# A change to a kernel

A Trainium2 kernel in raw Bass. Each change is traced through the code before it is run; then its result is given, and at the end why.

## The inputs

The reference program's inputs, by name, type and shape:

~~~text
x: float32 [32, 64, 256]
ctx_1024: float32 [32, 1601, 256]
L0_xattn_Wq: float32 [256, 256]
L0_xattn_Wk: float32 [256, 256]
L0_xattn_Wv: float32 [256, 256]
L0_attn_Wq: float32 [256, 64]
L0_attn_Wk: float32 [256, 64]
L0_attn_Wv: float32 [256, 256]
L0_ffn_w1: float32 [1024, 256]
L0_ffn_conv_w: float32 [1024, 1, 3]
L0_ffn_conv_b: float32 [1024]
L0_ffn_w2: float32 [256, 1024]
L1_xattn_W_kv: float32 [256, 512]
L1_xattn_W_q: float32 [256, 256]
L1_xattn_W_proj: float32 [256, 256]
L1_xattn_b_proj: float32 [256]
L1_attn_Wq: float32 [16, 16, 16]
L1_attn_Wk: float32 [16, 16, 16]
L1_attn_Wv: float32 [16, 16, 16]
L1_attn_W_O: float32 [256, 256]
L1_ffn_router_w: float32 [8, 256]
L1_ffn_gate_w: float32 [8, 1024, 256]
L1_ffn_up_w: float32 [8, 1024, 256]
L1_ffn_down_w: float32 [8, 256, 1024]
~~~

## The kernel

This version passes the check below. Parts that the changes do not touch are left out, as marked.

~~~python
from contextlib import ExitStack
import concourse.bass as bass
from concourse import mybir
ALU = mybir.AluOpType
ACT = mybir.ActivationFunctionType
F32 = mybir.dt.float32
F32R = mybir.dt.float32r
I32 = mybir.dt.int32
BF16 = mybir.dt.bfloat16
AX = mybir.AxisListType.X
P = 128
B, S, D = 32, 64, 256
# ... lines 13 to 18 left out
HEADS, HD = 16, 16
PAIRS = HEADS // 2
HPT = P // HD
HID = 1024
# ... lines 23 to 26 left out
TPC = CHUNK // P
# ... lines 28 to 38 left out
VW = HD + 1
# ... lines 40 to 54 left out
QUARTERS = 4
HPQ = HEADS // QUARTERS
WEIGHTS = dict(sq=64, sk=64, sv=D, cq=D, hq=P, hk=P, hv=P, router=EXPERTS)
# ... lines 58 to 62 left out
class Tally:
# ... lines 64 to 66 left out
    def up(self, n=1):
        self.done += n
        return self.now()
    def now(self, less=0):
        fixed = self.base + self.done - less
        return fixed if self.trip is None else self.trip * self.rate + fixed
# ... lines 73 to 78 left out
def build(nc, io, out):
    ctx = ExitStack()
    with ctx:
# ... lines 82 to 86 left out
        ident = sb("ident", [P, P])
# ... lines 88 to 96 left out
        xnT = sb("xnT", [P, KT, P])
# ... lines 98 to 105 left out
        cat = sb("cat", [P, D])
# ... lines 107 to 109 left out
        wo = sb("wo", [P, 4, D])
# ... lines 111 to 154 left out
        vals = sb_b("vals", [P, 2, KEY_TILES * HEADS * VW + HD])
# ... lines 156 to 164 left out
        sideB = sb_b("sideB", [P, 3584])
# ... lines 166 to 194 left out
        def bank(n, width=512, rows=slice(0, P), at=0):
            return PS[rows, 512 * n + at:512 * n + at + width]
# ... lines 197 to 201 left out
        att = cat[:, :]
# ... lines 203 to 207 left out
        s_s = work[:, 0, 512:640]
        p_s = work[:, 0, 640:768]
        pT_s = work[:, 0, 768:896]
        hs = ctxNf[:, 0:HT * CHUNK].rearrange("p (j t) -> p j t", j=HT)
        hq = hq_buf[:, :].bitcast(BF16).rearrange("p (j t) -> p j t", j=HT)
        xq = [big[:, 2176 + 128 * n:2304 + 128 * n].bitcast(BF16) for n in range(TPC)]
        xn_f = [big[:, 2688 + 256 * n:2944 + 256 * n] for n in range(TPC)]
        xqT = big[:, 128:640].bitcast(BF16).rearrange("p (k t) -> p k t", k=KT)
        diag = big[:, 640:1152].rearrange("p (k t) -> p k t", k=TPC)
        rowscale = big[:, 1152:1664]
        hpad = [work[:, 0, 600 * n:600 * n + BPC * (S + 2)].rearrange("p (b t) -> p b t", b=BPC) for n in range(3)]
        hacc = [work[:, 1, 512 * n:512 * n + 512] for n in range(2)]
        hmax = big[:, 1664:2176]
        qT = sideB[:, 0:256].rearrange("p (k t) -> p k t", k=KT)
        sqT = sideB[:, 256:512].rearrange("p (k t) -> p k t", k=KT)
# ... lines 223 to 229 stand in the diff
        def vals_of(n, t):
            all_of = vals[:, n, 0:KEY_TILES * HEADS * VW].rearrange("p (t h d) -> p t h d", h=HEADS, d=VW)
            return all_of[:, t, :, :]
        s4_max = small[:, 40:44]
        s4_nmax = [small[:, 44 + 4 * n:48 + 4 * n] for n in range(2)]
        s4_sum = [small[:, 52 + 4 * n:56 + 4 * n] for n in range(2)]
        s4_inv = [small[:, 60 + 4 * n:64 + 4 * n] for n in range(2)]
        logits, rp, ro1, ro2, rc = (rt[:, P * n:P * n + P].rearrange("p (t e) -> p t e", e=EXPERTS) for n in range(5))
        def unit_parts(m):
            gate, up = (m[:, KT * UJ * P * n:KT * UJ * P * (n + 1)].rearrange("p (k h) -> p k h", k=KT) for n in range(2))
            return gate, up, m[:, 2 * KT * UJ * P:UW].rearrange("p (j n) -> p j n", j=UJ)
        S_ = {n: sem(n) for n in """
            first_in weights_in consts_ready ctxT_in ctxN_in ctxB_in wkv_in out_stored
            vec_step pool_step ln_var ln_rstd xn_ready xn_ps xnT_ready xs_ready xs_ps xsT_ready
            fold_ps fold_ready tern_sum tern_ps
            qk_ps qk_ready scores_ps nmax_ready probsA_ready pT_ps pT_ready av_ps att_ready attT_ps attT_ready outA_ps x_done
            qkv_ps qkv_ready ss_ps snmax_ready sp_ready spT_ps spT_ready so_ps
            xq_ready xqT_ps xqT_ready diag_ready rows_ps rows_ready h_ps h_scaled conv_mid conv_done silu_done odd_scaled
# ... lines 248 to 254 stand in the diff
            g_ps u_ps silu_g_ready hidden_ready h_hi_ready h_lo_ready down_ps eo_ready added
            """.split()}
        s = type("Sems", (), S_)
        block = ctx.enter_context(nc.Block())
        NCONST = 22
        raw = ctxNf
        wqT_raw, wkT_raw, wv_raw = (raw[:, 512 * n:512 * n + 512].rearrange("p (k n) -> p k n", k=KT) for n in range(3))
        w1_raw = work[:, 0, 0:KT * HID]
        w2_raw = work[:, 1, 0:HT * D]
        first_loads = [
            (wqT_raw, io["w_xqT"]), (wkT_raw, io["w_xkT"]), (wv_raw, io["w_xv"]),
            (x[:, :, :], io["x"]), (w1_raw, io["w1T"]), (w2_raw, io["w2T"])]
        loads = [(w[n][:, :, :], io["w_" + n]) for n in WEIGHTS] + [
            (wo[:, :, :], io["w_o"]), (bias_p[:, :], io["b_p"]), (convw[:, :, :], io["conv_w"]), (convb[:, :], io["conv_b"])]
        FIRST_IN = 16 * len(first_loads)
# ... lines 270 to 275 left out
        def _(sp):
# ... lines 277 to 293 left out
            for h in range(HEADS):
                g, j = divmod(h, 4)
                sp.dma_start(w_cp4[32 * j:32 * j + HD, g, :], io["w_cp"][h % HPT * HD:h % HPT * HD + HD, h // HPT, :]).then_inc(s.cp_in, 16)
            for a in range(KT):
# ... lines 298 to 300 left out
                if not a:
                    sp.wait_ge(s.x_done, XDONE_F)
# ... lines 303 to 312 left out
            sp.wait_ge(s.x_done, XDONE_B)
# ... lines 314 to 343 left out
        def _(g):
            step = Tally(A=2, F=1, B=2)
            var = Tally(A=2, F=TPC, B=2)
            g.memset(ident[:, :], 0.0).then_inc(s.consts_ready, 1)
# ... lines 348 to 358 left out
            g.affine_select(out=ident[:, :], in_=ident[:, :], compare_op=ALU.not_equal, fill=1.0, base=0,
                            pattern=[[-1, P]], channel_multiplier=1).then_inc(s.consts_ready, 1)
            g.affine_select(out=head_of[:, :], in_=head_of[:, :], compare_op=ALU.is_ge, fill=0.0, base=0,
                            pattern=[[-HD, HPT]], channel_multiplier=1).then_inc(s.consts_ready, 1)
# ... lines 363 to 365 left out
            g.affine_select(out=head_of[:, :], in_=head_of[:, :], compare_op=ALU.is_ge, fill=0.0, base=HD - 1,
                            pattern=[[HD, HPT]], channel_multiplier=-1).then_inc(s.consts_ready, 1)
# ... lines 368 to 373 left out
            for j in range(4):
                g.affine_select(out=spread[:, j, :], in_=spread[:, j, :], compare_op=ALU.not_equal, fill=1.0, base=-(32 * j + HD),
# ... lines 376 to 383 left out
            def rsqrt(mv=mv, rstd=rstd):
                g.wait_ge(s.ln_var, var.up())
                g.tensor_tensor(rstd[:, 0:1], mv[:, 1:2], eps[:, :], ALU.add).then_inc(s.pool_step, 1)
                g.wait_ge(s.pool_step, step.up())
                g.tensor_tensor(rstd[:, 1:2], rstd[:, 0:1], neghalf[:, :], ALU.pow).then_inc(s.ln_rstd, 1)
            def rsqrt_tiles(mv, rstd, tiles):
                g.wait_ge(s.ln_var, var.up(tiles))
                g.tensor_tensor(rstd[:, 0, :], mv[:, :, 1], eps[:, 0:1].broadcast_to([P, tiles]), ALU.add).then_inc(s.pool_step, 1)
                g.wait_ge(s.pool_step, step.up())
                g.tensor_tensor(rstd[:, 1, :], rstd[:, 0, :], neghalf[:, 0:1].broadcast_to([P, tiles]), ALU.pow).then_inc(s.ln_rstd, 1)
            def enter(phase, i, first=0):
                for t in (step, var):
                    t.enter(phase, i, first)
            def leave(phase, n, first=0):
                for t in (step, var):
# ... lines 399 to 401 left out
            with g.Fori(1, TILES - 1) as i:
                enter("A", i, 1)
                rsqrt(mv_s, rstd_s)
                rsqrt()
            leave("A", TILES - 2, 1)
            rsqrt(mv_s, rstd_s)
            rsqrt(mv_s, rstd_s)
            hsc = Tally(F=HT)
            rows = Tally(F=2)
            with g.Fori(0, CHUNKS) as c:
                enter("F", c)
                hsc.enter("F", c)
                rows.enter("F", c)
# ... lines 415 to 425 left out
            leave("F", CHUNKS)
            qb = Tally(B=1)
            sqk = Tally(B=3)
            s4p = Tally(B=QUARTERS)
# ... lines 430 to 439 left out
            def split_ctx(part):
                a, half = divmod(part, CTX_PARTS)
                cols = slice(half * (NKP // CTX_PARTS), (half + 1) * (NKP // CTX_PARTS))
# ... lines 443 to 449 left out
            def split_queries():
# ... lines 451 to 453 left out
                g.wait_ge(s.q_lo_ready, qb.now())
            def spread_keys(q):
                a, h = divmod(q * HPQ, HPT)
                if q >= 2:
                    g.wait_ge(s.s4_ps, s4p.up())
                g.tensor_tensor(skbd[q % 2], skT[:, a, None, :].broadcast_to([P, HPQ, P]),
                                head_of[:, h:h + HPQ, None].broadcast_to([P, HPQ, P]), ALU.mult).then_inc(s.skbd_ready, 1)
            def pool_pair(first, last):
                if not first:
                    g.wait_ge(s.sc_ps, scp.now())
# ... lines 464 to 470 left out
                if not first:
                    g.wait_ge(s.sqkv_ready, sqk.up(3))
# ... lines 473 to 480 left out
                if not last:
# ... lines 482 to 488 left out
                    g.wait_ge(s.sc_ps, scp.now() + KEY_TILES)
# ... lines 490 to 511 left out
            g.wait_ge(s.sqkv_ready, sqk.up(3))
            for q in range(QUARTERS):
# ... lines 514 to 543 left out
        def _(act):
            names = dict(xn_ps=dict(A=1, B=2, M=TPC), xs_ps=dict(A=1), qk_ps=dict(A=1), nmax=dict(A=1), attT=dict(A=1), qkv=dict(A=1),
                         snmax=dict(A=1), spT=dict(A=1),
                         xqT=dict(F=TPC), rows=dict(F=2), conv=dict(F=HT),
                         proj=dict(B=2 * len(PIECES)), sc=dict(B=2 * KEY_TILES), pv=dict(B=2),
                         qB=dict(B=1), sqkv=dict(B=1), s4=dict(B=QUARTERS), p4T=dict(B=QUARTERS), qbd=dict(B=2),
                         ctx=dict(B=2 * KT * 16), qmul=dict(B=1), k_lo=dict(B=2 * len(K_PIECES)))
# ... lines 551 to 557 left out
            def copy_xnT(at=0):
                act.wait_ge(s.xn_ps, T["xn_ps"].up())
                act.copy(xnT[:, :, :].rearrange("p k t -> p (k t)"), bank(at, 256)).then_inc(s.xnT_ready, 1)
            act.wait_ge(s.consts_ready, NCONST)
            act.copy(identb[:, :], ident[:, :]).then_inc(s.consts_ready, 1)
            act.wait_ge(s.fold_ps, 1)
            act.copy(fold[:, :, :].rearrange("p k n -> p (k n)"), bank(0)).then_inc(s.fold_ready, 1)
            act.wait_ge(s.fold_ps, 2)
            act.copy(vout[:, :, :].rearrange("p k n -> p (k n)"), bank(1)).then_inc(s.fold_ready, 1)
            def copy_qkT():
                act.wait_ge(s.qk_ps, T["qk_ps"].up())
                act.copy(qkT.rearrange("p k t -> p (k t)"), bank(0, 256, at=256)).then_inc(s.qk_ready, 1)
            def copy_xsT():
                act.wait_ge(s.xs_ps, T["xs_ps"].up())
                act.copy(xsT.rearrange("p k t -> p (k t)"), bank(1, 256)).then_inc(s.xsT_ready, 1)
            def copy_qkv():
                act.wait_ge(s.qkv_ps, T["qkv"].up())
                act.copy(qk_s, bank(1, 256, slice(0, 64), 256)).then_inc(s.qkv_ready, 1)
                act.copy(v_s, bank(2, 256)).then_inc(s.qkv_ready, 1)
# ... lines 577 to 580 left out
            def copy_pT_s():
                act.wait_ge(s.spT_ps, T["spT"].up())
                act.copy(pT_s, bank(1, P)).then_inc(s.spT_ready, 1)
            def act_pair_a(first, last):
# ... lines 585 to 599 left out
                act.copy(attT[:, :, :].rearrange("p k t -> p (k t)"), bank(5, 256)).then_inc(s.attT_ready, 1)
# ... lines 601 to 603 left out
            with act.Fori(1, TILES - 1) as i:
                enter("A", i, 1)
                act_pair_a(False, False)
            leave("A", TILES - 2, 1)
# ... lines 608 to 612 left out
            with act.Fori(0, CHUNKS) as c:
                enter("F", c)
                for k in range(TPC):
                    act.wait_ge(s.xqT_ps, T["xqT"].up())
                    act.copy(xqT[:, :, k * P:k * P + P], bank((0, 4)[k % 2], P).bitcast(BF16).rearrange("p (k t) -> p k t", k=KT))\
                       .then_inc(s.xqT_ready, 1)
                act.wait_ge(s.rows_ps, T["rows"].up())
                act.copy(rowscale, bank(1)).then_inc(s.rows_ready, 1)
# ... lines 621 to 624 left out
                act.copy(rowscale, bank(5)).then_inc(s.rows_ready, 1)
            leave("F", CHUNKS)
            def evac(piece, n):
# ... lines 628 to 631 left out
                if kind == "k":
                    c, width = PROJ_CHUNKS[b]
                    p = pieces_evac[0] - 1
                    if p >= 2:
                        act.wait_ge(s.k_lo_ready, T["k_lo"].now() + p - 1)
                    act.copy(k_raw[p % 2][:, 0:width], bank(at, width)).then_inc(s.k_raw_ready, 1)
                    act.copy(k_hi[:, n, a, c:c + width], bank(at, width)).then_inc(s.k_hi_ready, 1)
                elif b - a == 2:
                    act.copy(vals_of(n, slice(a, b))[:, :, :, 0:HD], bank(at).rearrange("p (t h d) -> p t h d", h=HEADS, d=HD)).then_inc(s.v_ready, 1)
                else:
                    act.copy(vals_of(n, a)[0:LAST_KEYS, :, 0:HD], bank(at, D, slice(0, LAST_KEYS)).rearrange("p (h d) -> p h d", d=HD)).then_inc(s.v_ready, 1)
            def round_ctx(part):
                a, half = divmod(part, CTX_PARTS)
                cols = slice(half * (NKP // CTX_PARTS), (half + 1) * (NKP // CTX_PARTS))
                if half == 0:
                    act.wait_ge(s.ctxB_in, T["ctx"].up(16))
                act.copy(ctx_hi[:, a, cols], ctx_raw[:, cols]).then_inc(s.ctx_hi_ready, 1)
            pieces_evac = [0]
            def finish(g):
                if g == 2:
                    copy_xnT(7)
                if g == 3:
# ... lines 654 to 660 stand in the diff
                    for k in range(HPQ):
                        act.activation(s4[n][:, k, :], s4[n][:, k, :], ACT.Exp, bias=s4_nmax[n][:, k:k + 1], scale=HD ** -0.5,
                                       accum_out=s4_sum[n][:, k:k + 1]).then_inc(s.p4_ready, 1)
                if g in (6, 8, 10, 12):
                    act.wait_ge(s.p4T_ps, T["p4T"].up())
                    act.copy(p4T.rearrange("p h t -> p (h t)"), bank(7)).then_inc(s.p4T_ready, 1)
            def prepare(g):
                if g == 19:
                    copy_xnT(7)
                if g == 20:
                    act.wait_ge(s.qB_ps, T["qB"].up())
                    act.mul(qT.rearrange("p k t -> p (k t)"), bank(7, 256), HD ** -0.5).then_inc(s.qB_ready, 1)
                    act.wait_ge(s.qB_ready, T["qmul"].up())
                    act.copy(q_hi[:, :, :].rearrange("p k t -> p (k t)"), qT.rearrange("p k t -> p (k t)")).then_inc(s.q_hi_ready, 1)
            def copy_sums():
                act.wait_ge(s.pv_done, T["pv"].up())
                act.copy(sums_sb[:, :], bank(4, D)).then_inc(s.sums_ready, 1)
            def act_pair(first, last):
                for b in range(2):
# ... lines 680 to 688 left out
                    for t in range(KEY_TILES):
                        g = b * KEY_TILES + t
                        rows = slice(0, keys_of(t))
# ... lines 692 to 706 left out
            act.copy(wkv_hi[:, :, :].rearrange("p k n -> p (k n)"), wkv_raw).then_inc(s.wkv_hi_ready, 1)
            prepare(19)
            prepare(20)
            for part in range(KT * CTX_PARTS):
                round_ctx(part)
            pieces_evac[0] = 0
            for piece in PIECES:
                evac(piece, 0)
            T["k_lo"].up(len(K_PIECES))
            for part in range(KT * CTX_PARTS):
                round_ctx(part)
            act_pair(True, False)
            with act.Fori(1, TILES - 1) as i:
                enter("B", i, 1)
                act_pair(False, False)
# ... lines 722 to 728 stand in the diff
                    act.wait_ge(s.xn_ps, T["xn_ps"].up())
                    act.copy(xnT_m[n][:, :, :].rearrange("p k t -> p (k t)"), bank(n, D)).then_inc(s.xnT_ready, 1)
            act.wait_ge(s.rexp_in, 1)
            act.activation(rp, logits, ACT.Exp).then_inc(s.rexp_out, 1)
            def round_wide(u):
                act.wait_ge((s.raw0_in, s.raw1_in, s.raw2_in)[u % RAWS], 16 * (u // RAWS + 1))
                if u >= 2:
                    act.wait_ge(s.u_ps, 2 * (u - 1))
                act.copy(unit_hi[u % 2][:, 0:UP_GATE], unit_raw[u % RAWS][:, 0:UP_GATE]).then_inc(s.wide_hi, 1)
            def round_down(u):
                if u >= 2:
                    act.wait_ge(s.down_ps, u - 1)
                act.copy(unit_hi[u % 2][:, UP_GATE:UW], unit_raw[u % RAWS][:, UP_GATE:UW]).then_inc(s.down_hi, 1)
            def round_x(i):
                act.wait_ge(s.xgT_ps, i + 1)
                if i >= 2:
                    act.wait_ge(s.u_ps, 4 * (i - 1))
                act.copy(xT_hi[i % 2][:, :, :].rearrange("p k t -> p (k t)"), bank(6)).then_inc(s.xg_hi_ready, 1)
# ... lines 747 to 751 left out
            def round_hidden(m):
# ... lines 753 to 756 left out
                act.copy(h_hi[u % 2][:, 2 * pair:2 * pair + 2, :], hidden[m % 2][:, :, :]).then_inc(s.h_hi_ready, 1)
# ... lines 758 to 762 left out
                    round_wide(u + 1)
                silu_pair(2 * u)
                if u:
                    round_hidden(2 * u - 1)
                silu_pair(2 * u + 1)
                round_hidden(2 * u)
                if u % 2 and u + 1 < UNITS:
                    round_x((u + 1) // 2)
                if u + 1 < UNITS:
                    round_down(u + 1)
            round_hidden(2 * UNITS - 1)
        @block.tensor
        def _(pe):
            names = dict(xn=dict(A=1, B=2, M=TPC), xnT=dict(A=1, B=2, M=TPC), xs=dict(A=1), xsT=dict(A=1), qk=dict(A=1), probsA=dict(A=1), pT=dict(A=4),
                         att=dict(A=1), attT=dict(A=1), qkv=dict(A=2), sp=dict(A=1), spT=dict(A=1),
                         xq=dict(F=TPC), xqT=dict(F=TPC), diag=dict(F=2), h_scaled=dict(F=HT), hmax=dict(F=1), hq=dict(F=HT),
# ... lines 779 to 785 stand in the diff
                for t in T.values():
                    t.enter(phase, i, first)
            def leave(phase, n, first=0):
                for t in T.values():
                    t.leave(phase, n, first)
            pe.wait_ge(s.first_in, FIRST_IN)
            pe.wait_ge(s.consts_ready, NCONST + 1)
            for o in range(KT):
                for k in range(KT):
                    mm = pe.matmul(bank(0, D, at=o * D), wqT_raw[:, k, o * P:o * P + P], wkT_raw[:, k, :], start=k == 0, stop=k == KT - 1)
            mm.then_inc(s.fold_ps, 1)
            for o in range(KT):
                for k in range(KT):
                    mm = pe.matmul(bank(1, D, at=o * D), wkT_raw[:, k, o * P:o * P + P], wv_raw[:, k, :], start=k == 0, stop=k == KT - 1)
            mm.then_inc(s.fold_ps, 1)
            pe.wait_ge(s.fold_ready, 2)
            def transpose_xn(to=0):
                pe.wait_ge(s.xn_ready, T["xn"].up())
                for k in range(KT):
                    mm = pe.transpose(bank(to, P, at=k * P), xn[:, k * P:k * P + P], ident[:, :])
                mm.then_inc(s.xn_ps, 1)
            def queries_a():
                pe.wait_ge(s.xnT_ready, T["xnT"].up())
                for o in range(KT):
                    for k in range(KT):
                        mm = pe.matmul(bank(0, P, at=256 + o * P), fold[:, k, o * P:o * P + P], xnT[:, k, :], start=k == 0, stop=k == KT - 1)
                mm.then_inc(s.qk_ps, 1)
            def transpose_xs():
                pe.wait_ge(s.xs_ready, T["xs"].up())
                for k in range(KT):
                    mm = pe.transpose(bank(1, P, at=k * P), xs[:, k * P:k * P + P], ident[:, :])
                mm.then_inc(s.xs_ps, 1)
            def project_s():
                pe.wait_ge(s.xsT_ready, T["xsT"].up())
                for n, m in enumerate(("sq", "sk")):
                    for k in range(KT):
                        pe.matmul(bank(1, P, slice(0, 64), 256 + n * P), w[m][:, k, :], xsT[:, k, :], start=k == 0, stop=k == KT - 1)
# ... lines 823 to 828 left out
            def transpose_p_s():
                pe.wait_ge(s.sp_ready, T["sp"].up())
                pe.transpose(bank(1, P), p_s, ident[:, :]).then_inc(s.spT_ps, 1)
            def weigh_s():
                pe.wait_ge(s.spT_ready, T["spT"].up())
                pe.matmul(bank(2, D, at=256), pT_s, v_s, start=True, stop=True).then_inc(s.so_ps, 1)
                T["x_done"].up()
            def pe_pair_a(first, last):
                pe.wait_ge(s.qk_ready, T["qk"].up())
                pe.wait_ge(s.ctxT_in, T["ctx"].up(16))
                for n, (c, width) in enumerate(KEY_CHUNKS):
                    for k in range(KT):
                        for b in range(2):
                            mm = pe.matmul(bank(4 + n, width, slice(b * S, b * S + S)), qkT[:, k, b * S:b * S + S],
# ... lines 843 to 848 left out
                for t in range(KEY_TILES):
                    to = (5, 6, 7, 0)[t // 4]
                    mm = pe.transpose(bank(to, P, slice(0, keys_of(t)), (t % 4) * P), probsA[:, t * P:t * P + keys_of(t)], ident[:, :])
# ... lines 852 to 855 left out
                pe.wait_ge(s.ctxN_in, T["ctx"].now())
                for t in range(KEY_TILES):
                    if t % 4 == 0:
                        pe.wait_ge(s.pT_ready, T["pT"].up())
                    rows = slice(0, keys_of(t))
                    for b in range(2):
                        mm = pe.matmul(bank(4, D, slice(b * S, b * S + S)), probsAT[rows, t, b * S:b * S + S], ctxN[rows, b, t, :],
# ... lines 863 to 871 left out
                for k in range(KT):
                    mm = pe.transpose(bank(5, P, at=k * P), att[:, k * P:k * P + P], ident[:, :])
# ... lines 874 to 880 left out
                T["x_done"].up()
# ... lines 882 to 887 left out
            with pe.Fori(1, TILES - 1) as i:
                enter("A", i, 1)
                pe_pair_a(False, False)
            leave("A", TILES - 2, 1)
# ... lines 892 to 897 left out
            with pe.Fori(0, CHUNKS) as c:
                enter("F", c)
# ... lines 900 to 919 left out
                for k in range(TPC):
                    mm = pe.transpose(bank(4, P, at=k * P), hmax[:, k * P:k * P + P], ident[:, :])
# ... lines 922 to 927 left out
                for k in range(TPC):
                    if k >= 2:
                        pe.wait_ge(s.x_done, T["x_done"].up())
# ... lines 931 to 933 left out
                T["x_done"].up(2)
            leave("F", CHUNKS)
            count = [0]
            def project(piece, n):
# ... lines 938 to 941 left out
                if p >= 2 and p - 2 < len(K_PIECES):
                    pe.wait_ge(s.k_hi_ready, T["k_sb"].now() + p - 1)
                elif p >= 2:
                    pe.wait_ge(s.v_ready, T["v_sb"].now() + p - 1 - len(K_PIECES))
                if kind == "k":
                    c, width = PROJ_CHUNKS[b]
                    cols = slice(a * P, a * P + P)
# ... lines 949 to 952 left out
                else:
                    for t in range(a, b):
                        rows = slice(0, keys_of(t))
                        keys = slice(t * P, t * P + keys_of(t))
# ... lines 957 to 962 left out
            def maxima(n, u):
                pair, half = divmod(u, 2)
                if u >= 2:
                    pe.wait_ge(s.mx_red, T["mx"].now() + u - 1)
# ... lines 967 to 972 left out
            def weigh(n, t):
                rows = slice(0, keys_of(t))
                pe.wait_ge(s.pr_ready, T["pr"].up())
                for g in range(4):
                    for j in range(4):
                        h = 4 * g + j
                        mine = (t * HEADS + h) * VW
                        mm = pe.matmul(bank(4, S, slice(32 * j, 32 * j + 32), g * S), vals[rows, n, mine:mine + 32],
                                       probs[rows, t % PROBS, at_head(h):at_head(h) + S],
                                       start=t == 0 and g == 0, stop=t == KEY_TILES - 1, skip_group_check=True)
                if t == KEY_TILES - 1:
                    mm.then_inc(s.pv_done, 1)
            def end_batch(n, fin):
                pe.wait_ge(s.sums_ready, T["sums"].up())
                if n == 0 and fin:
                    pe.wait_ge(s.p4T_ready, T["p4T"].now() + 1)
                pe.matmul(bank(7, D), spread[:, :, :].rearrange("p j d -> p (j d)"), sums_sb[:, :], start=True, stop=True).then_inc(s.den_ps, 1)
            def finish(g):
                if g == 0:
# ... lines 992 to 995 left out
                    mm.then_inc(s.po_ps, 1)
                if g == 2:
                    transpose_xn(7)
                if g == 3:
                    pe.wait_ge(s.v_ready, T["v_sb"].now())
                    pe.wait_ge(s.xnT_ready, T["xnT"].up())
                    for n, m in enumerate(("hq", "hk")):
                        for a in range(KT):
                            pe.matmul(bank(7, P, at=(2 * n + a) * P), w[m][:, a, :], xnT[:, a, :], start=True, stop=True)
                    for a in range(KT):
                        mm = pe.matmul(bank(6, P, at=a * P), xnT[:, a, :], w["hv"][:, a, :], start=True, stop=True)
                    mm.then_inc(s.sqkv_ps, 1)
                if g in (4, 6, 8, 10):
                    q = (g - 4) // 2
                    if q == 0:
                        pe.wait_ge(s.k_lo_ready, T["k_sb"].now())
                        pe.wait_ge(s.sqkv_ready, T["sqkv"].up(3))
                    else:
                        pe.wait_ge(s.s4_masked, T["s4_masked"].up())
                    pe.wait_ge(s.skbd_ready, T["skbd"].up())
                    pe.matmul(bank(6), sqT[:, q // 2, :], skbd[q % 2].rearrange("p h t -> p (h t)"), start=True, stop=True)\
# ... lines 1017 to 1022 stand in the diff
                    mm.then_inc(s.p4T_ps, 1)
# ... lines 1024 to 1037 stand in the diff
                    catv = cat[:, :].rearrange("p (i r) -> p r i", r=4)
                    for r in range(4):
                        for b in range(2):
                            rows = slice(b * S, b * S + S)
                            mm = pe.matmul(bank(5 + b, D, rows), catv[rows, r, :], wo[rows, r, :], start=r == 0, stop=r == 3)
                    mm.then_inc(s.wo_ps, 1)
                    T["x_done"].up(3)
            def prepare(g):
                if g == 19:
                    transpose_xn(7)
                if g == 20:
                    pe.wait_ge(s.xnT_ready, T["xnT"].up())
                    for o in range(KT):
                        for k in range(KT):
                            mm = pe.matmul(bank(7, P, at=o * P), w["cq"][:, k, o * P:o * P + P], xnT[:, k, :], start=k == 0, stop=k == KT - 1)
                    mm.then_inc(s.qB_ps, 1)
            def pe_batch(n, first, last):
# ... lines 1055 to 1057 left out
                pe.wait_ge(s.k_lo_ready, T["k_sb"].now())
                pe.wait_ge(s.qbd_hi_ready, T["qbd"].up())
                pe.wait_ge(s.qbd_lo_ready, T["qbd"].now())
# ... lines 1061 to 1076 left out
                pe.transpose(bank(2, P), m8[:, :, :].rearrange("p c x -> p (c x)"), ident[:, :]).then_inc(s.m8T_ps, 1)
# ... lines 1078 to 1083 left out
                for t in range(KEY_TILES):
                    rows = slice(0, keys_of(t))
                    keys = slice(t * P, t * P + keys_of(t))
                    halves = [(r, slice(64 * r, 64 * r + 64)) for r in range(2)]
                    for r, part in halves:
                        pe.matmul(bank(2 * (t % 2) + r, 512, rows), onesb[part, rows], shift[part, :], start=True, stop=False, skip_group_check=True)
                    for a in range(KT):
                        for keys_part, queries in ((k_hi, qbd_hi), (k_hi, qbd_lo), (k_lo, qbd_hi)):
                            for r, part in halves:
                                mm = pe.matmul(bank(2 * (t % 2) + r, 256, rows, a * 256), keys_part[part, n, a, keys],
                                               queries[part, n, a, r * 256:r * 256 + 256], start=False, stop=keys_part is k_lo, skip_group_check=True)
# ... lines 1095 to 1102 left out
                for n in range(2):
                    pe_batch(n, first, last)
            pe.wait_ge(s.x_done, XDONE_F)
            prepare(19)
            prepare(20)
            count[0] = 0
            pe.wait_ge(s.wkv_lo_ready, 1)
            pe.wait_ge(s.ctx_lo_ready, T["ctxB"].up(KT * CTX_PARTS))
            for piece in PIECES:
                project(piece, 0)
            T["k_sb"].up(len(K_PIECES))
            T["v_sb"].up(len(V_PIECES))
            pe_pair(True, False)
            for i in range(1, TILES - 1):
                pe_pair(False, False)
# ... lines 1118 to 1124 stand in the diff
                    pe.wait_ge(s.xn_ready, T["xn"].up())
                    for k in range(KT):
                        mm = pe.transpose(bank(n, P, at=k * P), xrow[:, c * TPC + n, k * P:k * P + P], ident[:, :])
                    mm.then_inc(s.xn_ps, 1)
                for n in range(TPC):
                    pe.wait_ge(s.xnT_ready, T["xnT"].up())
                    for k in range(KT):
                        mm = pe.matmul(bank(4 + n, EXPERTS), xnT_m[n][:, k, :], w["router"][:, k, :], start=k == 0, stop=k == KT - 1)
                    mm.then_inc(s.logits_ps, 1)
            pe.wait_ge(s.mask_ready, 1)
            pe.matmul(bank(3, P, at=P), below[:, :], mask[:, :, :].rearrange("p t e -> p (t e)"), start=True, stop=True)
            pe.matmul(bank(3, P, at=2 * P), ones[:, :], mask[:, :, :].rearrange("p t e -> p (t e)"), start=True, stop=True).then_inc(s.ranks_ps, 1)
            pe.wait_ge(s.rsum_ready, 1)
            pe.matmul(bank(7, 2 * EXPERTS), ones[:, :], rsmall[:, 40:40 + 2 * EXPERTS], start=True, stop=True).then_inc(s.rsum_ps, 1)
            def transpose_tile(i):
# ... lines 1140 to 1142 left out
                for k in range(KT):
                    for n in range(SUBS):
                        mm = pe.transpose(bank(6, P, at=k * SLOT_TILE + n * P), xg[i % TOKEN_BUFS][:, n, k * P:k * P + P], ident[:, :])
                mm.then_inc(s.xgT_ps, 1)
            def up_and_gate(u):
# ... lines 1148 to 1153 left out
                for pair in range(2):
# ... lines 1155 to 1157 left out
                    for at, hi, lo, done in ((m % 2, gate_hi, gate_lo, s.g_ps), (2 + m % 2, up_hi, up_lo, s.u_ps)):
                        for j in range(2):
                            to = bank(at, SLOT_TILE, at=j * SLOT_TILE)
                            for k in range(KT):
                                cols = slice((2 * pair + j) * P, (2 * pair + j) * P + P)
# ... lines 1163 to 1166 left out
            def down(u):
# ... lines 1168 to 1172 left out
                for n in range(SUBS):
                    if not half and i:
                        pe.wait_ge(s.eo_ready, (i - 1) * SUBS + n + 1)
                    cols = slice(n * P, n * P + P)
                    for j in range(UJ):
                        pe.matmul(bank(4 + n, D), h_hi[u % 2][:, j, cols], out_hi[:, j, :], start=j == 0 and half == 0, stop=False)
                        pe.matmul(bank(4 + n, D), h_hi[u % 2][:, j, cols], out_lo[:, j, :], start=False, stop=False)
                        mm = pe.matmul(bank(4 + n, D), h_lo[u % 2][:, j, cols], out_hi[:, j, :], start=False, stop=j == UJ - 1 and half == 1)
                mm.then_inc(s.down_ps, 1)
            transpose_tile(0)
            for u in range(UNITS):
                up_and_gate(u)
                if u % 2 and u + 1 < UNITS:
                    transpose_tile((u + 1) // 2)
                if u:
                    down(u - 1)
            down(UNITS - 1)
        @block.vector
        def _(v):
            names = dict(step=dict(A=7, F=43, B=21),
                         rstd=dict(A=2, F=1, B=2), scores=dict(A=1), pT=dict(A=4), probsA=dict(A=1), av=dict(A=1), outA=dict(A=1),
# ... lines 1194 to 1200 stand in the diff
                for t in T.values():
                    t.enter(phase, i, first)
            def leave(phase, n, first=0):
                for t in T.values():
                    t.leave(phase, n, first)
            def own():
                return T["step"].up()
            def layer_norm(xi):
                moments(xi)
                return normalize(xi)
            def moments(xi, stat=stat, mv=mv):
                v.bn_stats(stat[:, :], xi).then_inc(s.vec_step, 1)
                v.wait_ge(s.vec_step, own())
                v.tensor_copy(carrier_v[:, :], eps[:, :])
                v.bn_aggr(mv[:, :], stat[:, :]).then_inc(s.ln_var, 1)
# ... lines 1216 to 1218 left out
            def moments_of(tiles, to, mv):
                for k, xk in enumerate(tiles):
                    v.bn_stats(to[:, k, :], xk).then_inc(s.vec_step, 1)
                v.wait_ge(s.vec_step, T["step"].up(len(tiles)))
# ... lines 1223 to 1225 left out
            def diagonals(at):
                for k in range(TPC):
                    ins = v.tensor_scalar(diag[:, k, :], ident[:, :], small[:, at + k:at + k + 1], None, ALU.mult)
                    if k < TPC - 1:
                        ins.then_inc(s.vec_step, 1)
                T["step"].up(TPC - 1)
# ... lines 1232 to 1243 left out
            v.wait_ge(s.vec_step, T["step"].up(2))
# ... lines 1245 to 1250 left out
            v.wait_ge(s.vec_step, T["step"].up(2))
# ... lines 1252 to 1260 left out
            def norm_s(xi):
                v.wait_ge(s.x_done, T["x_done"].now())
# ... lines 1263 to 1272 left out
            def add_s(xi):
# ... lines 1274 to 1277 left out
                v.scalar_tensor_tensor(xi, bank(2, D, at=256), small[:, 7:8], xi, ALU.mult, ALU.add).then_inc(s.x_done, 1)
                T["x_done"].up()
            def vec_pair_a(before, xi, after):
# ... lines 1281 to 1288 left out
                for q in range(4):
# ... lines 1290 to 1292 left out
                    else:
                        v.tensor_copy(probsAT[0:LAST_KEYS, 12, :], bank(0, P, slice(0, LAST_KEYS))).then_inc(s.pT_ready, 1)
# ... lines 1295 to 1304 left out
                v.tensor_tensor(xi, bank(3, D, at=256), xi, ALU.add).then_inc(s.x_done, 1)
                T["x_done"].up()
            vec_pair_a(None, x[:, 0, :], x[:, 1, :])
            v.wait_ge(s.weights_in, WEIGHTS_IN)
            with v.Fori(1, TILES - 1) as i:
                enter("A", i, 1)
                vec_pair_a(tile_of_x(i - 1), tile_of_x(i), tile_of_x(i + 1))
            leave("A", TILES - 2, 1)
# ... lines 1313 to 1316 left out
            v.wait_ge(s.x_done, XDONE_A)
            for n in range(3):
                v.memset(hpad[n], 0.0).then_inc(s.vec_step, 1)
            v.wait_ge(s.vec_step, T["step"].up(3))
            with v.Fori(0, CHUNKS) as c:
                enter("F", c)
# ... lines 1323 to 1330 left out
                v.wait_ge(s.vec_step, T["step"].up(TPC))
# ... lines 1332 to 1364 left out
                v.wait_ge(s.vec_step, T["step"].up(2))
# ... lines 1366 to 1374 left out
                for k in range(TPC):
                    xk = x[:, bass.ds(c * TPC + k, 1), :].rearrange("p a n -> p (a n)")
                    v.wait_ge(s.o_ps, T["o"].up())
                    v.scalar_tensor_tensor(xk, bank(6 + k % 2, D), small[:, 32 + k:33 + k], xk, ALU.mult, ALU.add).then_inc(s.x_done, 1)
                T["x_done"].up(TPC)
                v.wait_ge(s.x_done, T["x_done"].now())
            leave("F", CHUNKS)
# ... lines 1382 to 1387 left out
            def maxima(b, first):
# ... lines 1389 to 1396 left out
                v.wait_ge(s.mx_red, T["mx"].now())
# ... lines 1398 to 1404 left out
                for r in range(2):
                    for part in range(2):
                        rows = slice(64 * r + 32 * part, 64 * r + 32 * part + PAIRS)
                        for a in range(KT):
                            mine = slice(rows.start + 4 * a + 2 * r, rows.start + 4 * a + 2 * r + 2)
                            ins = v.tensor_tensor(shift[rows, a * 256:a * 256 + 256].rearrange("p (h q) -> p h q", h=2),
                                                  sh8[rows, part, None, :].broadcast_to([PAIRS, 2, P]),
                                                  ident[rows, mine, None].broadcast_to([PAIRS, 2, P]), ALU.mult)
                        ins.then_inc(s.shift_ready, 1)
            def finish(g, xi):
                if g == 0:
                    v.wait_ge(s.po_ps, T["po"].up())
                    v.tensor_tensor(xi, bank(7, D), xi, ALU.add).then_inc(s.vec_step, 1)
                    v.wait_ge(s.vec_step, own())
                    v.tensor_tensor(xi, xi, bias_p[:, :], ALU.add).then_inc(s.x_done, 1)
                    v.wait_ge(s.x_done, T["x_done"].up())
                    v.tensor_copy(carrier_v[:, :], eps[:, :])
                    moments(xi)
                if g == 1:
                    normalize(xi).then_inc(s.xn_ready, 1)
                if g in (4, 6, 8, 10):
                    q = (g - 4) // 2
                    if q >= 2:
                        v.wait_ge(s.p4T_ps, T["p4T"].up())
                    v.wait_ge(s.s4_ps, T["s4"].up())
                    v.tensor_tensor(s4[q % 2], bank(6).rearrange("p (h t) -> p h t", h=HPQ),
                                    causal[:, None, :].broadcast_to([P, HPQ, P]), ALU.add).then_inc(s.vec_step, 1)
                    v.wait_ge(s.vec_step, own())
                    v.tensor_reduce(s4_max, s4[q % 2], AX, ALU.max).then_inc(s.vec_step, 1)
                    v.wait_ge(s.vec_step, own())
                    v.tensor_scalar(s4_nmax[q % 2], s4_max, -(HD ** -0.5), None, ALU.mult).then_inc(s.s4_masked, 1)
# ... lines 1436 to 1449 stand in the diff
                        v.tensor_tensor(xi[rows, :], bank(5 + b, D, rows), xi[rows, :], ALU.add).then_inc(s.x_done, 1)
                    T["x_done"].up(2)
            def prepare(g, xi):
                if g == 17:
                    moments(xi)
                if g == 18:
                    normalize(xi).then_inc(s.xn_ready, 1)
            def vec_pair(before, after):
                for b in range(2):
                    maxima(b, before is None)
                    for t in range(KEY_TILES):
                        if before is not None:
                            finish(b * KEY_TILES + t, before)
                        if after is not None:
                            prepare(b * KEY_TILES + t, after)
            prepare(17, x[:, 0, :])
            prepare(18, x[:, 0, :])
            v.wait_ge(s.wkv_hi_ready, 1)
            v.tensor_tensor(wkv_lo[:, :, :].rearrange("p k n -> p (k n)"), wkv_raw,
                            wkv_hi[:, :, :].bitcast(F32).rearrange("p k n -> p (k n)"), ALU.subtract).then_inc(s.wkv_lo_ready, 1)
            vec_pair(None, x[:, 1, :])
            with v.Fori(1, TILES - 1) as i:
                enter("B", i, 1)
                vec_pair(tile_of_x(i - 1), tile_of_x(i + 1))
# ... lines 1474 to 1480 stand in the diff
            v.wait_ge(s.ln_rstd, T["rstd"].up())
            for c in range(CHUNKS):
                for n in range(TPC):
                    v.tensor_scalar(xrow[:, c * TPC + n, 0:D], x[:, c * TPC + n, :], mv_m[:, c * TPC + n, 0:1],
                                    rstd_m[:, 1, c * TPC + n:c * TPC + n + 1], ALU.subtract, ALU.mult).then_inc(s.xn_ready, 1)
                for n in range(TPC):
                    v.wait_ge(s.logits_ps, T["logits"].up())
                    v.tensor_copy(logits[:, c * TPC + n, :], bank(4 + n, EXPERTS)).then_inc(s.logits_sb, 1)
            v.wait_ge(s.logits_sb, TILES)
            def rows16(at):
                return small[:, at:at + TILES]
            def wide(a):
                return a[:, :, None].broadcast_to([P, TILES, EXPERTS])
            ranks = rank[:, None, :].broadcast_to([P, TILES, EXPERTS])
            v.tensor_reduce(rows16(0), logits, AX, ALU.max).then_inc(s.vec_step, 1)
# ... lines 1496 to 1520 left out
            v.wait_ge(s.vec_step, T["step"].up(2))
# ... lines 1522 to 1528 left out
            v.wait_ge(s.vec_step, T["step"].up(2))
# ... lines 1530 to 1541 left out
            v.wait_ge(s.vec_step, T["step"].up(2))
# ... lines 1543 to 1549 left out
            v.wait_ge(s.vec_step, T["step"].up(2))
            v.tensor_scalar(base, base, float(SLOT_TILE), None, ALU.mult).then_inc(s.vec_step, 1)
            v.tensor_reduce(expert_f[:, :], past[:, 1:EXPERTS, :].rearrange("p e i -> p i e"), AX, ALU.add).then_inc(s.vec_step, 1)
            v.wait_ge(s.vec_step, T["step"].up(2))
# ... lines 1554 to 1561 left out
            v.wait_ge(s.vec_step, T["step"].up(2))
            v.tensor_reduce(slot_f[:, 0, :], rc, AX, ALU.add).then_inc(s.vec_step, 1)
            v.tensor_reduce(slot_f[:, 1, :], rp, AX, ALU.add).then_inc(s.vec_step, 1)
            v.wait_ge(s.vec_step, T["step"].up(2))
# ... lines 1566 to 1571 left out
            v.wait_ge(s.vec_step, T["step"].up(2))
# ... lines 1573 to 1625 left out
def kernel(**inputs):
# ... lines 1627 to 1633 left out
    def by_head(m):
        out = np.zeros((P, KT, P), m.dtype)
        for h in range(HEADS):
            r = (h % HPT) * HD
            out[r:r + HD, h // HPT, r:r + HD] = m[h]
# ... lines 1639 to 1645 left out
    def unit(e, half):
        mine = slice(half * HID // 2, (half + 1) * HID // 2)
        three = a["L1_ffn_gate_w"][e, mine].T, a["L1_ffn_up_w"][e, mine].T, a["L1_ffn_down_w"][e, :, mine].T
        return np.concatenate([rows(m).reshape(P, -1) for m in three], axis=1)
    wo = a["L1_attn_W_O"].reshape(4, 64, D).transpose(1, 0, 2)
    arrays = {
# ... lines 1652 to 1661 left out
        "w_o": np.concatenate([wo, wo]),
# ... lines 1663 to 1674 left out
~~~

## The check

Each version is built for the chip and then run in the instruction-level simulator with its race detector on. The run must end, and the outputs must be finite and agree with the reference within bounds. A version can fail by a data race, a semaphore race, a deadlock, NaN or inf, wrong values, a read of memory that it has not written, or a refusal by the build. The simulator fills memory that was never written with NaN and refuses most reads of bytes that still belong to an earlier tile.

## Change 1, to the kernel above

~~~diff
--- before.py
+++ after.py
@@ -223,7 +223,7 @@
         skT = sideB[:, 512:768].rearrange("p (k t) -> p k t", k=KT)
         s4 = [sideB[:, 768 + 512 * n:1280 + 512 * n].rearrange("p (h t) -> p h t", h=HPQ) for n in range(2)]
         skbd = [sideB[:, 1792 + 512 * n:2304 + 512 * n].rearrange("p (h t) -> p h t", h=HPQ) for n in range(2)]
-        v4 = sideB[:, 2816:3072]
+        v4 = sideB[:, 2816:3088]
         p4T = sideB[:, 3072:3584].rearrange("p (h t) -> p h t", h=HPQ)
         k_raw = [sideB[:, 768 + 512 * n:1280 + 512 * n] for n in range(2)]
         wkv_raw = probs[:, 0, :]
@@ -248,7 +248,7 @@
             hmax_ready hmaxT_ps hq_ready o_ps
             wkv_hi_ready wkv_lo_ready ctx_hi_ready ctx_lo_ready proj_ps k_raw_ready k_hi_ready k_lo_ready v_ready mx_ps mx_red m8_ready m8T_ps shift_ready
             qB_ps qB_ready q_hi_ready q_lo_ready qbd_hi_ready qbd_lo_ready sc_ps pr_ready pv_done sums_ready den_ps cp_zero cp_in ones_ready attn_ready
-            po_ps sqkv_ps sqkv_ready skbd_ready s4_ps s4_masked p4_ready p4T_ps p4T_ready o4_ps cat_ready wo_ps
+            po_ps sqkv_ps sqkv_ready skbd_ready s4_ps s4_masked p4_ready p4T_ps p4T_ready o4_ps weighed4_ready o4T_ps cat_ready wo_ps
             logits_ps logits_sb gates_ready rexp_in rexp_out rsum_ready rsum_ps
             ids_ready mask_ready ranks_ps slots_ready experts_ready pads_in x_spread sum_in tile0_in tile1_in tile2_in raw0_in raw1_in raw2_in
             xgT_ps xg_hi_ready xg_lo_ready wide_hi wide_lo down_hi down_lo
@@ -654,7 +654,7 @@
                     act.wait_ge(s.sqkv_ps, T["sqkv"].up())
                     act.copy(sqT.rearrange("p k t -> p (k t)"), bank(7, 256)).then_inc(s.sqkv_ready, 1)
                     act.copy(skT.rearrange("p k t -> p (k t)"), bank(7, 256, at=256)).then_inc(s.sqkv_ready, 1)
-                    act.copy(v4, bank(6, 256)).then_inc(s.sqkv_ready, 1)
+                    act.copy(v4[:, 0:D], bank(6, 256)).then_inc(s.sqkv_ready, 1)
                 if g in (5, 7, 9, 11):
                     n = (g - 5) // 2 % 2
                     act.wait_ge(s.s4_masked, T["s4"].up())
@@ -722,7 +722,7 @@
             leave("B", TILES - 2, 1)
             act_pair(False, True)
             copy_sums()
-            for g in range(16):
+            for g in range(17):
                 finish(g)
             for c in range(CHUNKS):
                 for n in range(TPC):
@@ -779,7 +779,7 @@
                          k_sb=dict(B=2 * len(K_PIECES)), v_sb=dict(B=2 * len(V_PIECES)), mx=dict(B=2 * MAX_UNITS), m8=dict(B=2), shift=dict(B=8),
                          qbd=dict(B=2), pr=dict(B=2 * KEY_TILES),
                          attn=dict(B=2), sums=dict(B=2), sqkv=dict(B=3), skbd=dict(B=QUARTERS), s4_masked=dict(B=QUARTERS), p4=dict(B=QUARTERS * HPQ), p4T=dict(B=QUARTERS),
-                         cat=dict(B=QUARTERS), x_done=dict(A=2, F=TPC, B=3),
+                         weighed4=dict(B=QUARTERS), cat=dict(B=QUARTERS), x_done=dict(A=2, F=TPC, B=3),
                          ctx=dict(A=16), ctxB=dict(B=2 * KT * CTX_PARTS))
             T = {k: Tally(**v) for k, v in names.items()}
             def enter(phase, i, first=0):
@@ -1017,6 +1017,8 @@
                       .then_inc(s.s4_ps, 1)
                 if g in (6, 8, 10, 12):
                     q = (g - 6) // 2
+                    if q >= 2:
+                        pe.wait_ge(s.cat_ready, T["cat"].up())
                     pe.wait_ge(s.p4_ready, T["p4"].up(HPQ))
                     for k in range(HPQ):
                         mm = pe.transpose(bank(7, P, at=k * P), s4[q % 2][:, k, :], ident[:, :])
@@ -1024,14 +1026,22 @@
                 if g in (7, 9, 11, 13):
                     q = (g - 7) // 2
                     if q:
-                        pe.wait_ge(s.cat_ready, T["cat"].up())
+                        pe.wait_ge(s.weighed4_ready, T["weighed4"].up())
                     if q in (0, 3):
                         pe.wait_ge(s.v_ready, T["v_sb"].now())
                     pe.wait_ge(s.p4T_ready, T["p4T"].up())
                     for k in range(HPQ):
-                        mm = pe.matmul(bank(5, HD, at=k * HD), p4T[:, k, :], v4[:, (q * HPQ + k) * HD:(q * HPQ + k + 1) * HD], start=True, stop=True)
+                        mine = (q * HPQ + k) * HD
+                        mm = pe.matmul(bank(5, P, slice(32 * k, 32 * k + 32)), v4[:, mine:mine + 2 * HD], p4T[:, k, :],
+                                       start=True, stop=True, skip_group_check=True)
                     mm.then_inc(s.o4_ps, 1)
+                    if q:
+                        pe.transpose(bank(7, P), xnT[:, (q - 1) % 2, :], ident[:, :]).then_inc(s.o4T_ps, 1)
                 if g == 15:
+                    pe.wait_ge(s.weighed4_ready, T["weighed4"].up())
+                    pe.wait_ge(s.cat_ready, T["cat"].up())
+                    pe.transpose(bank(7, P), xnT[:, 1, :], ident[:, :]).then_inc(s.o4T_ps, 1)
+                if g == 16:
                     T["s4_masked"].up()
                     pe.wait_ge(s.cat_ready, T["cat"].up())
                     pe.matmul(bank(7, 1), ones[:, :], ones[:, 0:1], start=True, stop=True)
@@ -1118,7 +1128,7 @@
             pe_pair(False, True)
             weigh(1, KEY_TILES - 1)
             end_batch(1, True)
-            for g in range(16):
+            for g in range(17):
                 finish(g)
             for c in range(CHUNKS):
                 for n in range(TPC):
@@ -1194,7 +1204,7 @@
                          ss=dict(A=1), sp=dict(A=1), so=dict(A=1), x_done=dict(A=2, F=TPC, B=3),
                          rows=dict(F=2), h_ps=dict(F=HT), mid=dict(F=HT), silu=dict(F=HT), hmaxT=dict(F=1), o=dict(F=TPC), odd=dict(F=HT // 2),
                          mx=dict(B=2 * MAX_UNITS), m8T=dict(B=2), den=dict(B=2),
-                         po=dict(B=1), s4=dict(B=QUARTERS), p4=dict(B=QUARTERS * HPQ), p4T=dict(B=QUARTERS), o4=dict(B=QUARTERS), wo=dict(B=1),
+                         po=dict(B=1), s4=dict(B=QUARTERS), p4=dict(B=QUARTERS * HPQ), p4T=dict(B=QUARTERS), o4=dict(B=QUARTERS), o4T=dict(B=QUARTERS), cat=dict(B=QUARTERS), wo=dict(B=1),
                          logits=dict(M=TPC))
             T = {k: Tally(**q) for k, q in names.items()}
             def enter(phase, i, first=0):
@@ -1436,14 +1446,22 @@
                 if g in (7, 9, 11, 13):
                     q = (g - 7) // 2
                     v.wait_ge(s.p4_ready, T["p4"].up(HPQ))
+                    if q >= 2:
+                        v.wait_ge(s.cat_ready, T["cat"].up())
                     v.reciprocal(s4_inv[q % 2], s4_sum[q % 2]).then_inc(s.vec_step, 1)
-                    v.wait_ge(s.vec_step, own())
+                    T["step"].up()
                     v.wait_ge(s.o4_ps, T["o4"].up())
+                    v.tensor_copy(xnT[:, q % 2, :], bank(5, P)).then_inc(s.weighed4_ready, 1)
+                if g in (9, 11, 13, 15):
+                    q = (g - 9) // 2
+                    v.wait_ge(s.vec_step, T["step"].now())
+                    v.wait_ge(s.o4T_ps, T["o4T"].up())
                     v.tensor_tensor(cat[:, q * HPQ * HD:(q + 1) * HPQ * HD].rearrange("p (h e) -> p h e", h=HPQ),
-                                    bank(5, HPQ * HD).rearrange("p (h e) -> p h e", h=HPQ),
+                                    bank(7, P).rearrange("p (h x) -> p h x", h=HPQ)[:, :, 0:HD],
                                     s4_inv[q % 2][:, :, None].broadcast_to([P, HPQ, HD]), ALU.mult).then_inc(s.cat_ready, 1)
-                if g == 15:
+                if g == 16:
                     T["p4T"].up(2)
+                    T["cat"].up(2)
                     v.wait_ge(s.wo_ps, T["wo"].up())
                     for b in range(2):
                         rows = slice(b * S, b * S + S)
@@ -1474,7 +1492,7 @@
             leave("B", TILES - 2, 1)
             vec_pair(x[:, TILES - 2, :], None)
             end_batch(1)
-            for g in range(16):
+            for g in range(17):
                 finish(g, x[:, TILES - 1, :])
             v.wait_ge(s.x_done, XDONE_B)
             moments_of([x[:, k, :] for k in range(TILES)], moments_m, mv_m)
~~~

### Trace

1. The diff, hunk by hunk.
- `v4` grows to `sideB[:, 2816:3088]`; `p4T` still starts at 3072.
- New semaphores `weighed4_ready` and `o4T_ps`.
- ACT writes `v4[:, 0:D]`. The tail loops of ACT, PE and DVE become `range(17)`.
- PE gains tally `weighed4` (B=4); DVE gains `o4T` and `cat` (B=4 each).
- PE g=10, 12 wait on `cat_ready` before the bank 7 transposes.
- PE g=7..13 write bank 5 as [32, 128] per quadrant, then transpose `xnT[:, (q-1)%2, :]` into bank 7. g=15 does the last transpose; the W_O step moves to g=16.
- DVE g=7..13 copy bank 5 to `xnT`; g=9..15 scale bank 7 into `cat`; the residual add moves to g=16.

2. `v4` overlaps `p4T` by 16 columns. Who reads them? `mine = (q * HPQ + k) * HD` runs 0..240 and the slice is 32 wide. q=0,k=0 reads 0:32; q=2,k=3 reads 176:208; q=3,k=2 reads 224:256; q=3,k=3 reads 240:272. Only the last crosses, into `p4T[:, 0, 0:16]`. PE waits there for the fourth `p4T_ready`, so ACT has written those bytes. They are finite exponentials that fill the lower 16 rows of a quadrant. ACT writes only `v4[:, 0:D]`, so it does not damage `p4T`. The next write of `p4T` follows a later `p4T_ps` from PE. Ordered and written.

3. Shapes. Stationary [128, 32], moving [128, 128], output [32, 128] at partitions 32k. The PSUM page of the Trainium skill says a start clears the bits over the bank on the quadrants written, so four starts at 0, 32, 64 and 96 do not disturb each other. All 128 rows of `bank(5, P)` are written before the copy. The copy lands in `xnT[:, q%2, :]` as [32k+e, query]; the transpose gives [query, 32k+e]; `(h x)` with h=4 gives x=32, and `[:, :, 0:HD]` keeps e=0..15. The result goes to `cat` columns 64q..64q+63, matching the old layout. The extra 16 columns are dropped.

4. Can `xnT` be overwritten while still needed? Its real contents are read by PE at g=3 (`hq`, `hk`, `hv`). DVE writes it first at g=7 after `o4_ps`, which PE raises after g=3 in program order; matmuls complete in that order. The next ACT write, `copy_xnT(7)` at g=19, waits for `xn_ps`, raised after PE's g=15 transpose. Reuse within a trip: DVE g=11 (q=2) waits `cat_ready` 1, which followed `o4T_ps` 1, PE's read of half 0. At g=13, `cat_ready` 2 covers half 1. Closed.

5. Bank 5 between groups. PE g=9, 11, 13 wait `weighed4_ready` 1, 2, 3, which are DVE's copies of q=0, 1, 2. At g=15 the fourth is waited: four ups, B=4. The q=0 and q=3 `v_ready` waits stay. How projections protect bank 5 at their first pieces is in lines left out; the DVE read of q=2 stays at g=11, as before.

6. Bank 7, by trip of g:
- g=6: P^T of q=0. g=7 waits `p4T_ready` 1.
- g=8: P^T of q=1. g=9 waits `p4T_ready` 2, then the q=0 transpose lands there.
- g=10 waits `cat_ready` 1 (DVE's read at g=9), then P^T of q=2. g=11 waits `p4T_ready` 3, then the q=1 transpose.
- g=12 waits `cat_ready` 2, then P^T of q=3.
- g=13: q=2 transpose after `p4T_ready` 4.
- g=15 waits `cat_ready` 3, then the q=3 transpose. g=16 waits `cat_ready` 4, then the one-column matmul.
PE's `cat` goes up at 10, 12, 15 and 16: four, B=4.

7. Does `end_batch(0, True)` collide? It writes the denominators to bank 7 after `p4T_ready` `now()+1` = 4, hence between g=12 and g=13. Nothing printed inside g=13 waits for the DVE to have read them, and g=13 now writes bank 7. DVE's `vec_pair` is `maxima(b, ...)` followed by finish and prepare only, so the denominator read has to sit in `maxima(1, ...)`, whose printed end is the `shift_ready` loop with `def finish` directly after. The read therefore precedes those increments on the in-order DVE queue. PE's score matmuls of batch 1 read `shift`, and tally `shift=dict(B=8)` equals 2 batches × 4 increments. The wait itself is in lines left out, but it has to stand before the first score matmul. Whether finish(13) follows that wait is also unprinted, though finish goes tile by tile with the scores. Probably closed; this is the least visible place.

8. Any cycle? PE g=9 needs `weighed4` 1 from DVE g=7, which needs `o4_ps` 1 from PE g=7. DVE g=9 needs `o4_ps` 2 and `o4T_ps` 1, both from PE g=9. PE g=10 needs `cat` 1 from DVE g=9. DVE g=10 needs `s4_ps` 4, issued by PE g=10 ahead of the P^T block and gated by `s4_masked` 3 from DVE g=8. PE g=12 needs `cat` 2 from DVE g=11, which needs only PE g=11 and ACT g=9. DVE g=13 needs PE g=13; PE g=15 needs `weighed4` 4 and `cat` 3, both DVE g=13; DVE g=15 needs PE g=15; PE g=16 needs `cat` 4. In the tail the same sequence runs without `end_batch(0)`. No cycle.

9. DVE counts. The reciprocal's increment is now counted by `T["step"].up()` without an immediate wait, so the per-trip total of `step` is unchanged. At g=9 `T["step"].now()` covers that group's and the earlier reciprocal before `s4_inv` is read; at g=15 it covers q=3. `s4_inv[q%2]` rewritten at g=11 and g=13 follows `cat_ready` 1 and 2. DVE's `cat` goes up at 11 and 13, then `up(2)`: 4. `o4T` goes up at 9, 11, 13, 15: 4. All good.

10. Does the move to g=16 meet `prepare(17)`? DVE's g=16 ends before it, and PE writes bank 7 again at g=19 after g=16. `T["x_done"].up(3)` moves with the block. The tail's `range(17)` reaches g=16 on all three engines. Operand kinds: DVE reads one PSUM tensor per instruction; the transposes take `xnT` and `ident`, both from `sb`, as `xn` does.

11. Weighed: every counter closes per trip, the 16 overlapping columns are written and discarded, and no cycle appears. The riskiest new access is the g=13 transpose into bank 7 after the denominators, closed by DVE's order inside `maxima` and `shift_ready`. The forecast is a pass, with a bank 7 race as the remaining doubt.

Verdict before the run: it passes the check (chance of passing: 80 in 100).

### Result

The version passed the check. It also gave the right result on a Trainium2 chip.

## Why change 1 passed

A near version failed with a data race:

~~~text
RaceCondition: Single-core race (core 0)
READ(sideB) without proper synchronization with prior op WRITE(sideB) which is DVE instruction #825, but this READ is only synchronized with DVE instructions through #823.
Prior Instruction I-29174 : DVE TensorTensor wait:S[s4_ps]>=R[DVE_tmp_29171] out=[dt.float32@sideB_set+768:[[3584, 128], [1, 512]]] in=[dt.float32@PS_set+3072:[[4096, 128], [1, 512]], dt.float32@causal_set:[[128, 128], [0, 4], [1, 128]]] op=AluOpType.add  update:S[vec_step]++1
[cut]
~~~

From that version to this one:

~~~diff
--- before.py
+++ after.py
@@ -1205,5 +1205,5 @@
                          rows=dict(F=2), h_ps=dict(F=HT), mid=dict(F=HT), silu=dict(F=HT), hmaxT=dict(F=1), o=dict(F=TPC), odd=dict(F=HT // 2),
                          mx=dict(B=2 * MAX_UNITS), m8T=dict(B=2), den=dict(B=2),
-                         po=dict(B=1), s4=dict(B=QUARTERS), p4=dict(B=QUARTERS * HPQ), p4T=dict(B=QUARTERS), o4=dict(B=QUARTERS), o4T=dict(B=QUARTERS), wo=dict(B=1),
+                         po=dict(B=1), s4=dict(B=QUARTERS), p4=dict(B=QUARTERS * HPQ), p4T=dict(B=QUARTERS), o4=dict(B=QUARTERS), o4T=dict(B=QUARTERS), cat=dict(B=QUARTERS), wo=dict(B=1),
                          logits=dict(M=TPC))
             T = {k: Tally(**q) for k, q in names.items()}
@@ -1447,10 +1447,13 @@
                     q = (g - 7) // 2
                     v.wait_ge(s.p4_ready, T["p4"].up(HPQ))
+                    if q >= 2:
+                        v.wait_ge(s.cat_ready, T["cat"].up())
                     v.reciprocal(s4_inv[q % 2], s4_sum[q % 2]).then_inc(s.vec_step, 1)
+                    T["step"].up()
                     v.wait_ge(s.o4_ps, T["o4"].up())
                     v.tensor_copy(xnT[:, q % 2, :], bank(5, P)).then_inc(s.weighed4_ready, 1)
                 if g in (9, 11, 13, 15):
                     q = (g - 9) // 2
-                    v.wait_ge(s.vec_step, own())
+                    v.wait_ge(s.vec_step, T["step"].now())
                     v.wait_ge(s.o4T_ps, T["o4T"].up())
                     v.tensor_tensor(cat[:, q * HPQ * HD:(q + 1) * HPQ * HD].rearrange("p (h e) -> p h e", h=HPQ),
@@ -1459,4 +1462,5 @@
                 if g == 16:
                     T["p4T"].up(2)
+                    T["cat"].up(2)
                     v.wait_ge(s.wo_ps, T["wo"].up())
                     for b in range(2):
~~~

The easiest place to break was `vec_step`, which the DVE shares between the softmax chain and the reciprocal. At g=7 the reciprocal adds 1 without a wait. At g=8 the mask add writes `s4[0]`, and `v.wait_ge(s.vec_step, own())` must mean that add before `v.tensor_reduce(s4_max, s4[q % 2], ...)` reads it.

`T["step"].up()` directly after the reciprocal counts its increment at once, so with N counted before g=7 the g=8 wait asks for N+2. The near version counted it only through `own()` at g=9. Its g=8 wait asked for N+1, which the reciprocal alone supplies, so the reduction could start before the add had landed. The message fits: a write at `sideB_set+768`, which is `s4[0]`, from `PS_set+3072`, which is bank 6 (512 × 6), awaited only through #823 while the writer is #825. The cut message does not name the reader; g=8 and that reduction are likely. At g=10 the same lag of one would hit `s4[1]` (not run).

The wait rule comes from the code and the message. The Trainium skill's VectorE page adds that AWS's compiler treats a same-engine read after write as needing a semaphore.

`cat_ready` waits also guard `s4_inv` and the `xnT` halves.

The trace in hindsight. The forecast was right. Step 9 came nearest: it found the `step` total per trip unchanged, but never tried the waits between the reciprocal and its use, such as those at g=8 and g=10, where the place of the count decides. Its `cat_ready` 1 and 2 for `s4_inv` recount correctly.

Step 1 is false in "PE g=7..13 ... then transpose": `if q:` leaves g=7 out, as step 6 has it. Step 8 is false in "needs only PE g=11 and ACT g=9": DVE g=11 also waits for `cat_ready` 1 from DVE g=9; the finding of no cycle stands.

Steps 5 and 7 rested on left-out lines (projections on bank 5, the denominator read). The pass shows no race on bank 7 in the simulator.

To carry over. When an instruction's increment of a shared completion semaphore is no longer awaited at once, check that its count still goes up at that point, and recompute every wait on the semaphore between there and the deferred wait.
